# A change to a kernel

A Trainium2 kernel in raw Bass. Each change is traced through the code before it is run; then its result is given, and at the end why.

## The inputs

The reference program's inputs, by name, type and shape:

~~~text
x: float32 [32, 64, 1024]
cond_128: float32 [32, 128]
fside_S_0: float32 [64]
L0_cond_W0: float32 [128, 128]
L0_cond_b0: float32 [128]
L0_cond_W1: float32 [128, 128]
L0_cond_b1: float32 [128]
L0_cond_W2: float32 [128, 8]
L0_cond_b2: float32 [8]
L0_cond_weight: float32 [8, 64, 64, 1]
L0_cond_bias_k: float32 [8, 64]
L0_ffn_gate_w: float32 [1024, 8]
L0_ffn_expert_w: float32 [8, 1024, 1024]
L1_cond_weight: float32 [64, 16, 9]
L1_cond_c_weight: float32 [64, 128]
L1_ffn_weight: float32 [1024, 1024]
L1_ffn_lora_A: float32 [8, 1024, 16]
L1_ffn_lora_B: float32 [8, 16, 1024]
L1_ffn_gw1: float32 [32, 1024]
L1_ffn_gb1: float32 [32]
L1_ffn_ln_gamma: float32 [32]
L1_ffn_ln_beta: float32 [32]
L1_ffn_gw2: float32 [8, 32]
L1_ffn_gb2: float32 [8]
~~~

## The kernel

This version passes the check below. Parts that the changes do not touch are left out, as marked.

~~~python
from contextlib import ExitStack
import numpy as np
import concourse.bass as bass
from concourse import mybir
ALU = mybir.AluOpType
ACT = mybir.ActivationFunctionType
AX = mybir.AxisListType
F32 = mybir.dt.float32
F32R = mybir.dt.float32r
I32 = mybir.dt.int32
U32 = mybir.dt.uint32
P = 128
B, CH, H = 32, 64, 1024
N = B * CH
NT = N // P
# ... lines 16 to 21 stand in the diff
HG = 4 * E
TAPS, PAD = 9, 4
PH = 8
CP = P // PH
CQ = CH // CP
WINS = (TAPS - 1 + PH - 1) // PH + 1
MW = (H + 2 * PAD) // PH
MC = H // PH // P
# ... lines 30 to 32 left out
TG = NT // TQ
LN_EPS = 1e-5
QUAD = 4
QP = P // QUAD
SPARE = 640
EARLY_UPS = 11
LOADED = [2, 3, 4, 5, 6, 7]
G_AT, L_AT, R_AT = 0, 2 * E, 4 * E
QO = CH // QUAD
CREDIT, DMA_CREDIT = 1, 16
G1W = E * R + HG
def columns(widths):
    at, out = 0, {}
# ... lines 46 to 49 left out
CA, CA_W = columns([("emb", B), ("w0", P), ("w1", P), ("w2", K8), ("b0", 1), ("b1", 1), ("b2", K8), ("ident", P),
# ... lines 51 to 53 left out
class Chain:
    def __init__(self, eng, sem, base=0):
        self.eng, self.sem, self.base, self.n = eng, sem, base, 0
    def add(self, ins):
        ins.then_inc(self.sem, 1)
        self.n += 1
        return self.n
    def wait(self, n=None):
        self.eng.wait_ge(self.sem, self.base + (self.n if n is None else n))
    def link(self, ins):
        self.add(ins)
        self.wait()
ROW_OF = np.arange(P).reshape(2 * CQ, CP).T.reshape(-1)
def build(nc, x, x_t, kern, x_ph, consts_a, consts_b, expert_w, conv_w, down_w, lora_b, out):
    ctx = ExitStack()
    with ctx:
        def sb(name, shape, dt=F32):
            return ctx.enter_context(nc.sbuf_tensor(name, shape, dt))
        def sem(name):
            return ctx.enter_context(nc.semaphore(name))
        def dram(name, shape, dt=F32):
# ... lines 75 to 81 stand in the diff
        conv_sb = sb("conv_sb", [P, WINS, CQ, P])
        down_sb = sb("down_sb", [P, HC, G1W])
        def c(name, rows=P):
            a, b = CA[name]
            return ca[0:rows, a:b]
# ... lines 87 to 89 left out
        with nc.sbuf_tensor("weights_1", [P, 2, HC, H], F32R) as weights_1:
            pass
        res = sb("res", [P, NT, H])
        weights = [sb("weights_0", [P, 2, HC, H], F32R), weights_1]
# ... lines 94 to 106 left out
        def row(i, n=1):
            return work[:, i * H:(i + n) * H]
        x_sb = [res[:, t, :] for t in range(NT)]
        xt_pair = [row(2 * p, 2).rearrange("p (j k m) -> p k j m", j=2, k=HC) for p in range(2)]
        c0_sb = [row(4), row(5)]
        kern_sb = row(4, 2).rearrange("p (o i) -> p o i", o=QO)
        oh_lo = row(7)[:, 0:4 * P].rearrange("p (m n) -> p m n", m=4)
        oh_hi = row(7)[:, 4 * P:8 * P].rearrange("p (m n) -> p m n", m=4)
        raw = [row(i) for i in range(4)]
        yo = row(5)
        xg = row(4)
        yg = [row(0, 2).rearrange("p (k n) -> p k n", k=2),
              row(2, 2).rearrange("p (k n) -> p k n", k=2)]
        c1_rows = [row(n).rearrange("p (c m) -> p c m", c=HC) for n in (4, 0, 2)]
        down_all = row(6, 2).rearrange("p (t n) -> p t n", t=NT)
        x_first = [row(6), row(7)]
        lora_sb = row(1)
# ... lines 124 to 130 stand in the diff
        ctxb = sb("ctxb", [P, B, CH])
        early = ctxb[:, :, :].rearrange("p n o -> p (n o)")
        sel = early[:, 0:2 * NT * E].rearrange("p (t e) -> p t e", e=E)
        cmp = early[:, 2 * P:2 * P + E * (NT - 1)].rearrange("p (e t) -> p e t", e=E)
# ... lines 135 to 139 left out
        with nc.sbuf_tensor("first_out", [P, H], F32) as first_out:
# ... lines 141 to 146 left out
        at_e = sb("at_e", [B, K8])
        at_s = sb("at_s", [B, 1])
        at_r = sb("at_r", [B, 1])
# ... lines 150 to 156 stand in the diff
        gsum = sb("gsum", [P, E])
        aggb = sb("aggb", [P, NT])
        g_sb = sb("g_sb", [P, 2 * E])
# ... lines 160 to 164 left out
        pos_s = sb("pos_s", [P, 4], I32)
        lo_i = sb("lo_i", [P, 4], I32)
        hi_i = sb("hi_i", [P, 4], I32)
        lo_f = sb("lo_f", [P, 4])
        hi_f = sb("hi_f", [P, 4])
        idx_all = sb("idx_all", [P, P], I32)
# ... lines 171 to 173 left out
        pos_all = sb("pos_all", [P, NT * 2], I32)
        tl = sb("tl", [P, E])
        cumf = sb("cumf", [P, E + 1])
        cum = sb("cum", [P, E + 1], I32)
        cnt = sb("cnt", [P, E + 1], I32)
        dump = rk[:, 0, :, :].rearrange("p k e -> p (k e)")
        near_f = sb("near_f", [P, 1])
        near = sb("near", [P, 1], I32)
        wd = sb("wd", [P, NT])
        we = sb("we", [P, NT])
# ... lines 184 to 189 stand in the diff
        st = sb("st", [P, 6])
        mv = sb("mv", [P, 2])
        ve = sb("ve", [P, 1])
# ... lines 193 to 201 left out
        mx2_all = row(5)[:, 2 * NT:4 * NT].rearrange("p (t k) -> p t k", k=2)
        oh_all = row(5)[:, 4 * P:4 * P + 2 * NT * E].rearrange("p (t k e) -> p t k e", t=NT, k=2)
# ... lines 204 to 219 left out
        s_raw = [sem(f"s_raw_{j}") for j in range(4)]
        s_hi = sem("s_hi")
        s_lo = sem("s_lo")
# ... lines 223 to 241 left out
        s_cst = [sem(f"s_cst_{j}") for j in range(2)]
# ... lines 243 to 264 left out
        s_y0 = sem("s_y0")
        s_y1 = sem("s_y1")
        s_pad = sem("s_pad")
# ... lines 268 to 272 left out
        s_x1f = sem("s_x1f")
        s_x1h = sem("s_x1h")
        s_home = sem("s_home")
# ... lines 276 to 281 stand in the diff
        s_lora = sem("s_lora")
        s_cv = sem("s_cv")
        s_c1 = sem("s_c1")
# ... lines 285 to 304 left out
        s_ul = sem("s_ul")
        s_up = sem("s_up")
        s_fin = sem("s_fin")
# ... lines 308 to 323 stand in the diff
            rows = slice(b * CH, (b + 1) * CH)
            to = bd[rows, :, :].rearrange("i t (c b u) -> i t c b u", b=2, u=CQ)[:, :, g * QUAD:(g + 1) * QUAD, b, :]
            made = bank[g][rows, :].rearrange("i (c u t b) -> i t c u b", u=CQ, t=NT, b=2)[:, :, :, :, b]
            return to, made
        def c1_of(t):
            return c1_rows[max(t - (NT - 3), 0)] if isinstance(t, int) else c1_rows[0]
        def parts(t):
            return (l_hi2, l_lo2) if isinstance(t, int) and t == NT - 2 else (l_hi, l_lo)
        def result(t):
            if isinstance(t, int):
                return res[:, t - 1, :] if t > 0 else first_out[:, :]
            return res[:, bass.ds(t - 1, 1), :].rearrange("p o n -> p (o n)")
        def wait_apart(eng, sem_, value):
            eng.wait_ge(sem_, value)
            eng.sem_inc(s_apart, 1)
        @program.sync
        def _(sp):
            mlp = CA["ident"][1]
            sp.dma_start(ca[:, 0:mlp], consts_a[:, 0:mlp]).then_inc(s_mlp, 16)
            def load_x(t):
                sp.dma_start(x_sb[t], x[tile_rows(t), :]).then_inc(s_x[t], 16)
            def load_raw0(k):
                sp.dma_start(raw0[k % 2], expert_w[0, k, :, :]).then_inc(s_raw0[k % 2], 16)
            load_x(0)
            sp.dma_start(ca[:, mlp:CA_W], consts_a[:, mlp:CA_W]).then_inc(s_const, 16)
# ... lines 349 to 355 stand in the diff
            for t in range(2, NT):
                load_x(t)
                if t in (3, 5):
                    load_raw0((t - 3) // 2)
            for it in range(NT // 2):
                if it + 2 in LOADED:
                    sp.wait_ge(s_g, (it + 1) * QUAD)
                    n = LOADED.index(it + 2)
                    sp.dma_start(row(it % 2 * 2, 2), x_t[tile_rows(n), :]).then_inc(s_xtl[it % 2], 16)
                for j in range(2):
                    sp.wait_ge(s_cev[j], 2 * (it + 1))
                    sp.dma_start(c0_d[tile_rows(it * 2 + j), :], c0_sb[j]).then_inc(s_cst[j], 16)
# ... lines 368 to 375 stand in the diff
            sp.wait_ge(s_xg, 16)
            load_raw(bass.ds(1, 1), 0)
# ... lines 378 to 388 stand in the diff
                sp.wait_ge(s_ctxd, 16)
                sp.wait_ge(s_pall, 1)
# ... lines 391 to 415 stand in the diff
                for q in range(PH):
                    a = q // (PH // 2)
                    sp.dma_start(x1p[j][q * CP:(q + 1) * CP, :, :, a:a + MW - 1].rearrange("c b u w -> c (b u) w"),
                                  rows[:, q * P:(q + 1) * P]).then_inc(s_rel[j], 16)
            def rearrange(at, j, x1, free):
                wait_apart(sp, s_x1, x1)
                wait_apart(sp, s_cv, free)
                spread_phases(res[:, bass.ds(at, 1), :].rearrange("p o n -> p (o n)"), j)
            for j in range(2):
                sp.wait_ge(s_x1f, j + 1)
                spread_phases(x_first[j], j)
            total = sp.value_load(cum[0:1, E:E + 1], min_val=E, max_val=SLOTS)
# ... lines 428 to 430 left out
            with sp.Fori(1, NT // 2 - 1) as i:
                at = [sp.snap(i * 2 + j) for j in range(2)]
# ... lines 433 to 442 left out
            def store(t, cols):
                to = out[tile_rows(t), cols].rearrange("(m c) n -> c m n", c=CP)
                sp.dma_start(to, result(t)[:, cols]).then_inc(s_out, 16)
# ... lines 446 to 450 left out
            for t in range(EARLY_UPS, NT - 1):
                sp.wait_ge(s_fin, 2 * (t + 1))
                store(t, slice(0, H))
            sp.wait_ge(s_me1, NT + CREDIT)
            store(NT - 1, slice(HALF, H))
            sp.wait_ge(s_out, 16 * (NT + 1))
        @program.gpsimd
        def _(pool):
# ... lines 459 to 462 left out
            pool.memset(cumf[:, 0:1], 0.0).then_inc(s_init, 1)
            pool.wait_ge(s_ids, 1)
            for j in range(2):
                pool.wait_ge(s_cst[j], 16 * (NT // 2) + DMA_CREDIT)
# ... lines 467 to 478 stand in the diff
            def fetch_slots(e, start):
                first = pool.value_load(cum[0:1, bass.ds(e, 1)], min_val=0, max_val=SLOTS)
                count = pool.value_load(cnt[0:1, bass.ds(e, 1)], min_val=1, max_val=NT)
                with pool.Fori(start, count) as t:
                    g = first + t
                    pool.tensor_copy(idx[:, :], idx_all[:, bass.ds(pool.snap(e * NT + t), 1)]).then_inc(s_idx, 1)
                    wait_apart(pool, s_idx, g)
                    wait_apart(pool, s_tb, g + CREDIT)
                    gather()
# ... lines 488 to 495 stand in the diff
            pool.wait_ge(s_lo, (E + 1) * HC)
            def take_places(t, j):
                pool.tensor_copy(pos_c[j][:, :], pos_all[:, bass.ds(t * 2, 2)]).then_inc(s_pc, 1)
                wait_apart(pool, s_pc, t + 1)
            def fetch(j):
                for k in range(2):
                    pool.indirect_dma_start(yg[j][:, k, :], None, y_d,
# ... lines 503 to 508 stand in the diff
            fetch(0)
            second = pool.value_load(near[0:1, 0:1], min_val=E, max_val=SLOTS)
            wait_apart(pool, s_y0, second * 16 + DMA_CREDIT)
            wait_apart(pool, s_y1, second * 16 + DMA_CREDIT)
            fetch(1)
            pool.wait_ge(s_x1f, 2)
            take_places(2, 0)
            take_places(3, 1)
            total = pool.value_load(cum[0:1, E:E + 1], min_val=E, max_val=SLOTS)
            wait_apart(pool, s_y0, total * 16 + DMA_CREDIT)
            wait_apart(pool, s_y1, total * 16 + DMA_CREDIT)
            fetch(0)
            fetch(1)
            with pool.Fori(2, NT // 2) as i:
# ... lines 523 to 527 left out
        def _(act):
# ... lines 529 to 538 left out
            def take_turned(it, n):
# ... lines 540 to 542 left out
                if it >= 2 and n == 0:
                    act.wait_ge(s_g, (it - 1) * QUAD)
                j, h = divmod(n, 2)
                act.activation(xt_pair[it % 2][:, 4 * h:4 * h + 4, j, :],
                               bank[4][:, :].rearrange("p (k m) -> p k m", k=4), ACT.Copy).then_inc(s_xt, 1)
            def take_c0(it, j):
                act.wait_ge(s_c[j], it + 1)
                act.wait_ge(s_cst[j], it * 16 + DMA_CREDIT)
# ... lines 551 to 554 left out
            def round0(k):
                act.wait_ge(s_raw0[k % 2], (k // 2 + 1) * 16)
                act.activation(w_hi[0][:, k, :], raw0[k % 2], ACT.Copy).then_inc(s_hi, 1)
# ... lines 558 to 560 left out
            for g in range(QUAD // 2, QUAD):
                for b in range(2):
                    act.activation(*block(g, b), ACT.Copy).then_inc(s_bda, 1)
# ... lines 564 to 566 left out
            for it in range(NT // 2):
                last = it == NT // 2 - 1
# ... lines 569 to 576 left out
            def round_a(g):
                act.wait_ge(s_ta, g + 1)
                act.wait_ge(s_fa, g)
                act.activation(l_hi[:, 0:4, :], bank[2][:, :].rearrange("p (c m) -> p c m", c=4), ACT.Copy).then_inc(s_ha, 1)
            def round_b(g):
                act.wait_ge(s_tb, g + 1 + CREDIT)
                act.wait_ge(s_h1, g)
                act.activation(l_hi[:, 4:8, :], bank[3][:, :].rearrange("p (c m) -> p c m", c=4), ACT.Copy).then_inc(s_hb, 1)
            def round_w(e, odd, half):
                for k in range(HC // 2):
                    act.wait_ge(s_raw[k], e * 32 + (half + 1) * 16)
                    act.activation(w_hi[1 - odd][:, half * (HC // 2) + k, :], raw[k], ACT.Copy).then_inc(s_hi, 1)
            round_a(0)
            round_b(0)
# ... lines 591 to 598 stand in the diff
                act.wait_ge(s_y0, g * 16 + DMA_CREDIT)
                act.activation(yo[:, 0:HALF], bank[0][:, :], ACT.Copy).then_inc(s_e0, 1)
                act.wait_ge(s_e0, g + 1 + CREDIT)
                act.dma_start(y_d[rows, 0:HALF], yo[:, 0:HALF]).then_inc(s_y0, 16)
                round_a(g + 1)
                round_b(g + 1)
                act.wait_ge(s_y1, g * 16 + DMA_CREDIT)
                act.activation(yo[:, HALF:H], bank[1][:, :], ACT.Copy).then_inc(s_e1, 1)
                act.wait_ge(s_e1, g + 1 + CREDIT)
# ... lines 608 to 614 stand in the diff
            def round_c(t):
                act.wait_ge(s_c1, (t + 1) * 2)
                if not isinstance(t, int) or t < NT - 2:
                    act.wait_ge(s_m1, t)
                elif t == NT - 1:
                    act.wait_ge(s_m1, NT - 2)
                for h in range(2):
                    act.activation(parts(t)[0][:, h * 4:(h + 1) * 4, :], c1_of(t)[:, h * 4:(h + 1) * 4, :], ACT.Copy).then_inc(s_ch, 1)
# ... lines 623 to 627 left out
            with act.Fori(1, NT - 3) as t:
# ... lines 629 to 637 left out
            for h in range(2):
                act.activation(up_hi[:, h, :], lora_sb[:, h * HALF:(h + 1) * HALF], ACT.Copy).then_inc(s_uh, 1)
# ... lines 640 to 642 left out
            for q in range(TQ):
                act.wait_ge(s_twt, q + 1)
                act.activation(twt_hi[:, q, :], bank[4 + q][:, :], ACT.Copy).then_inc(s_th, 1)
        @program.vector
        def _(dve):
# ... lines 648 to 652 left out
            dve.tensor_scalar(at_n[:, :], at_m[:, :], -1.0, None, ALU.mult).then_inc(s_sm, 1)
            dve.wait_ge(s_const, 16)
            dve.tensor_reduce(gl[:, :], c("gate").rearrange("p (c e) -> p e c", e=E), AX.X, ALU.add).then_inc(s_gred, 1)
# ... lines 656 to 659 left out
            dve.tensor_copy(att_rep.rearrange("n (q k) -> n q k", q=QUAD)[:, :, 0:K8],
                            att[:, :].unsqueeze(1).to_broadcast([B, QUAD, K8])).then_inc(s_att, 1)
            dve.tensor_tensor(attx[:, :, :], c("ident", B)[:, 0:B].unsqueeze(2).to_broadcast([B, B, K8]),
                              att[:, :].unsqueeze(1).to_broadcast([B, B, K8]), ALU.mult).then_inc(s_attx, 1)
# ... lines 664 to 673 left out
            ch.link(dve.tensor_tensor(aggb_q, aggb_q, c("half").unsqueeze(1).to_broadcast([P, NT, 2]), ALU.mult))
            dve.tensor_reduce(aggb[:, :], aggb_q, AX.X, ALU.add).then_inc(s_aggb, 1)
# ... lines 676 to 689 left out
            def place(ch, it):
                dve.wait_ge(s_r, it + 1)
                ranks = bank[5][:, R_AT:R_AT + 2 * E].rearrange("p (j e) -> p j e", j=2)
                for k in range(2):
                    dve.tensor_tensor(rk[:, :, k, :], oh[:, :, k, :], ranks, ALU.mult).then_inc(s_rk, 1)
# ... lines 695 to 706 left out
                    dve.tensor_scalar(oh_lo[:, m, :], c("iota"), lo_f[:, m:m + 1], None, ALU.is_equal)
                    ins = dve.tensor_scalar(oh_hi[:, m, :], c("iota"), hi_f[:, m:m + 1],
                                            c("tok")[:, it * 2 + m // 2:it * 2 + m // 2 + 1], ALU.is_equal, ALU.mult)
# ... lines 710 to 735 left out
            def rest0(k):
                dve.wait_ge(s_hi, k + 1)
                dve.tensor_tensor(w_lo[0][:, k, :], raw0[k % 2], w_hi[0][:, k, :].bitcast(F32), ALU.subtract).then_inc(s_lo, 1)
# ... lines 739 to 756 left out
                rest0(k)
            dve.wait_ge(s_list, NT // 2)
            dve.tensor_copy(idx[:, :], bank[7][:, 0:1]).then_inc(s_ids, 1)
# ... lines 760 to 773 stand in the diff
                                  l_hi[:, 0:4, :].bitcast(F32), ALU.subtract).then_inc(s_la, 1)
            def rest_b(g):
                dve.wait_ge(s_hb, g + 1)
                dve.tensor_tensor(l_lo[:, 4:8, :], bank[3][:, :].rearrange("p (c m) -> p c m", c=4),
# ... lines 778 to 783 stand in the diff
            ch.link(dve.reciprocal(w_all[:, :, 0], ws[:, :]))
            ch.link(dve.tensor_scalar(near_f[:, :], tl[:, E - 1:E], 1.0, 1.0, ALU.min, ALU.add))
            ch.link(dve.tensor_tensor(near[:, :], near_f[:, :], cumf[:, E - 1:E], ALU.add))
# ... lines 787 to 794 stand in the diff
                for k in range(HC // 2):
                    at = half * (HC // 2) + k
                    dve.wait_ge(s_hi, e * HC + (HC + at + 1))
                    dve.tensor_tensor(w_lo[1 - odd][:, at, :], raw[k], w_hi[1 - odd][:, at, :].bitcast(F32),
                                      ALU.subtract).then_inc(s_lo, 1)
            def slot(g, e, odd, first):
                if first:
                    rest_w(e, odd, 0)
                rest_a(g + 1)
                rest_b(g + 1)
# ... lines 805 to 816 stand in the diff
            with dve.Fori(dve.snap(last_b + 1), second) as g:
                rest_a(g)
                rest_b(g)
            rest_w(E - 1, 1, 1)
            with dve.Fori(second, end) as g:
                rest_a(g)
                rest_b(g)
            ch = Chain(dve, s_x1h)
            for j in range(2):
                dve.wait_ge(s_xf[j], 16)
                dve.wait_ge(s_yg[j][0], 16)
                ch.link(dve.scalar_tensor_tensor(x_first[j], yg[j][:, 0, :], w_all[:, j, 0:1], x_first[j], ALU.mult, ALU.add))
                dve.wait_ge(s_yg[j][1], 16)
                dve.scalar_tensor_tensor(x_first[j], yg[j][:, 1, :], w_all[:, j, 1:2], x_first[j],
                                         ALU.mult, ALU.add).then_inc(s_x1f, 1)
            dve.wait_ge(s_late, 64)
            LC = 15
            def combine(ch, t, j, it):
                rows = res[:, bass.ds(t, 1), :].rearrange("p o n -> p (o n)")
                dve.wait_ge(s_xr[j], it * 16)
                dve.wait_ge(s_yg[j][0], (it + 1) * 16)
                w2 = w_all[:, bass.ds(t, 1), :].rearrange("p o k -> p (o k)")
                ch.link(dve.scalar_tensor_tensor(rows, yg[j][:, 0, :], w2[:, 0:1], rows,
                                                 ALU.mult, ALU.add))
                wait_apart(dve, s_yg[j][1], (it + 1) * 16)
                dve.scalar_tensor_tensor(rows, yg[j][:, 1, :], w2[:, 1:2], rows, ALU.mult, ALU.add).then_inc(s_x1, 1)
            def take_conv(t):
                at = 6 if isinstance(t, int) and t in (1, NT - 1) else 4
                out4 = c1_of(t).rearrange("p k (o b u) -> p b u k o", b=2, u=CQ)
                for b in range(2):
# ... lines 847 to 851 left out
                    dve.tensor_tensor(out4[:, b], ps, add.unsqueeze(2).to_broadcast([P, CQ, HC, CP]), ALU.add).then_inc(s_c1, 1)
# ... lines 853 to 882 left out
                ch.link(dve.tensor_tensor(ohv, c("iota")[:, 0:E].unsqueeze(1).to_broadcast([P, 2, E]),
                                          ixf2[:, :].unsqueeze(2).to_broadcast([P, 2, E]), ALU.is_equal))
# ... lines 885 to 887 left out
            def take_main(t, halves=range(2)):
                rows = res[:, bass.ds(t, 1), :].rearrange("p o (q w) -> p (o w) q", q=PH)
                to = result(t).rearrange("p (w q) -> p w q", q=PH)
# ... lines 891 to 898 left out
            def step(ch, t, j, it):
# ... lines 900 to 941 left out
            for q in range(TQ):
                rows = down_all[:, q * TG:(q + 1) * TG, :].rearrange("p t (e r) -> p (t e) r", r=R)
# ... lines 944 to 970 left out
        def _(pe):
# ... lines 972 to 985 left out
            def turn_x(it, n):
# ... lines 987 to 993 left out
                for k in range(4):
                    at = (4 * h + k) * P
                    mm = pe.transpose(bank[4][:, k * P:(k + 1) * P], x_sb[t][:, at:at + P], ident)
                mm.then_inc(s_t, 1)
            def gate_products(it):
# ... lines 999 to 1004 left out
                for k in range(HC):
                    at = k % QUAD * QP
                    mm = pe.matmul(bank[6][at:at + E, 0:2 * P], gatec[:, k, :], xt_pair[it % 2][:, k],
# ... lines 1008 to 1010 left out
            def turn_gate(it):
# ... lines 1012 to 1014 left out
                for j in range(2):
                    mm = pe.matmul(bank[5][:, G_AT + j * E:G_AT + (j + 1) * E], gt_sb[:, j * P:(j + 1) * P], c("pick"),
                                   start=True, stop=True)
                mm.then_inc(s_gg, 1)
            def mix(it, j, h):
# ... lines 1020 to 1024 left out
                mm = pe.matmul(bank[2 * j + h][:, :], bd[:, t, :], x_sb[t][:, h * HALF:(h + 1) * HALF], start=True, stop=True)
                if h == 1:
                    mm.then_inc(s_c[j], 1)
            def logits(it):
                pe.wait_ge(s_gev, it + 1)
                for j in range(2):
                    mm = pe.matmul(bank[5][:, L_AT + j * E:L_AT + (j + 1) * E], bd[:, it * 2 + j, :], g_sb[:, j * E:(j + 1) * E],
# ... lines 1032 to 1038 left out
            def lists(it, first, last):
                for m in range(4):
                    if m == 0 or last:
                        pe.wait_ge(s_hot, it + m + 1)
                    mm = pe.matmul(bank[7][:, 0:P], oh_lo[:, m, :], oh_hi[:, m, :], start=(first and m == 0), stop=(last and m == 3))
# ... lines 1044 to 1062 left out
            for o in range(QO):
                for g in range(QUAD):
                    rows = slice(g * QP, g * QP + K8)
                    mm = pe.matmul(bank[g][:, o * B:(o + 1) * B],
                                   kern_sb[rows, o, :],
                                   att_t[rows, :], start=True, stop=True)
            mm.then_inc(s_pe0, 1)
            gate_products(0)
            pe.wait_ge(s_bda, QUAD)
            pe.wait_ge(s_bdv, QUAD)
            for it in range(NT // 2):
                last = it == NT // 2 - 1
# ... lines 1075 to 1102 left out
            def transposes(g):
                pe.wait_ge(s_xg, (g + 1) * 16)
                for half, (bk, s) in enumerate(((2, s_ta), (3, s_tb))):
                    for k in range(4):
                        at = half * 4 + k
                        mm = pe.transpose(bank[bk][:, k * P:(k + 1) * P], xg[:, at * P:(at + 1) * P], ident)
                    mm.then_inc(s, 1)
            transposes(0)
            pe.wait_ge(s_cum, 1)
            def product(k, to, wh, wl, cols, more=False, left=(l_hi, l_lo)):
                for n, (a, b) in enumerate(((left[1], wh), (left[0], wh), (left[0], wl))):
                    mm = pe.matmul(to[:, :], a[:, k, :], b[:, k, cols * HALF:(cols + 1) * HALF],
                                   start=(k == 0 and n == 0), stop=(k == HC - 1 and n == 2 and not more))
                return mm
            def slot(g, e, odd, first):
                if first:
                    pe.wait_ge(s_lo, (e + 1) * HC)
                pe.wait_ge(s_e0, g + CREDIT)
                pe.wait_ge(s_la, g + 1)
                for k in range(HC):
                    if k == 4:
                        pe.wait_ge(s_lb, g + 1)
                    mm = product(k, bank[0], w_hi[odd], w_lo[odd], 0)
                mm.then_inc(s_h0, 1)
                transposes(g + 1)
                pe.wait_ge(s_e1, g + CREDIT)
                for k in range(HC):
                    mm = product(k, bank[1], w_hi[odd], w_lo[odd], 1)
# ... lines 1131 to 1137 stand in the diff
                pe.wait_ge(s_rel[j], landed)
                if free is not None:
                    pe.wait_ge(s_c1, free)
                for b in range(2):
                    for u in range(CQ):
                        for m in range(MC):
                            at = (u * MC + m) * P
                            for k in range(WINS):
                                mm = pe.matmul(bank[to + b][:, at:at + P], x1p[j][:, b, u, m * P + k:(m + 1) * P + k],
                                               conv_sb[:, k, u, :], start=(k == 0), stop=(k == WINS - 1))
                    mm.then_inc(s_cv, 1)
            def down(t):
                pe.wait_ge(s_c1, (t + 1) * 2)
                pe.wait_ge(s_g1e, t + CREDIT)
                for k in range(HC):
                    mm = pe.matmul(bank[2][:, 0:G1W], c1_of(t)[:, k, :], down_sb[:, k, :], start=(k == 0), stop=(k == HC - 1))
                mm.then_inc(s_g1, 1)
            def up(t, to, h, start):
                q, at = t // TG, (t % TG) * P
                for n, (a, b) in enumerate(((twt_lo, up_hi), (twt_hi, up_hi), (twt_hi, up_lo))):
                    mm = pe.matmul(to[:, :], a[:, q, at:at + P], b[:, h, :], start=(start and n == 0), stop=(n == 2))
                return mm
            def main(t, halves=range(2), more=False):
                for h in halves:
                    pe.wait_ge((s_me0, s_me1)[h], t + CREDIT)
                    for k in range(HC):
                        if h == 0 and k % 4 == 0:
                            pe.wait_ge(s_cl, t * 2 + k // 4 + 1)
                        mm = product(k, bank[h], w_hi[0], w_lo[0], h, more, parts(t))
                    if more:
                        mm = up(t, bank[h], h, False)
                    mm.then_inc((s_m0, s_m1)[h], 1)
            pe.wait_ge(s_pad, 4)
# ... lines 1171 to 1198 left out
            for q in range(TQ):
                pe.wait_ge(s_tw, q + 1)
                for t in range(q * TG, (q + 1) * TG):
                    mm = pe.transpose(bank[4 + q][:, (t % TG) * P:(t % TG + 1) * P], down_all[:, t, :], ident)
# ... lines 1203 to 1220 left out
def lay_out(i):
# ... lines 1222 to 1256 left out
    for qi in range(PH):
        for qo in range(PH):
            for k in range(WINS):
                tap = PH * k + (qi + PAD) % PH - qo
                if 0 <= tap < TAPS:
                    for g in range(CH // per):
                        u, at = divmod(g * per, CP)
# ... lines 1264 to 1299 left out
~~~

## The check

Each version is built for the chip and then run in the instruction-level simulator with its race detector on. The run must end, and the outputs must be finite and agree with the reference within bounds. A version can fail by a data race, a semaphore race, a deadlock, NaN or inf, wrong values, a read of memory that it has not written, or a refusal by the build. The simulator fills memory that was never written with NaN and refuses most reads of bytes that still belong to an earlier tile. The race detector takes semaphore waits and drains, with what follows from them, as order. Queue order serves between TensorE's matmuls and transposes, except in the row-tile case below; on another engine it does not order a compute instruction's write after an earlier compute instruction's read, whatever the distance. It also counts as data races, when nothing orders them, two engines on one PSUM bank and 32-partition quadrant, reads included; two matmuls from different row tiles of one tiling mode into one bank and quadrant; and two Pool instructions in which different Q7 cores both read or both write the same 16 partitions, the cores being counted from each operand's start partition. A wait on an engine's compute instruction covers its earlier compute instructions. Most reads of SBUF or PSUM bytes last written under another tensor's name are refused, padding included.

## Change 1, to the kernel above

~~~diff
--- before.py
+++ after.py
@@ -16,6 +16,8 @@
 E = 8
 K8 = 8
 SLOTS = 2 * NT + E - 1
+TAIL, PLAIN = 32, 2
+GROUPED = E - PLAIN
 HC = H // P
 HALF = H // 2
 R = 16
@@ -75,7 +77,7 @@
             return nc.dram_tensor(name, shape, dt, kind="Internal").ap()
         c0_d = dram("c0_scratch", [N, H])
         ctx_d = dram("ctx_scratch", [B, CH])
-        y_d = dram("y_scratch", [(SLOTS + 1) * P, H])
+        y_d = dram("y_scratch", [(SLOTS + 1) * P + (E - 2) * TAIL, H])
         bank = [ctx.enter_context(nc.psum_tensor(f"bank{i}", [P, 512], F32)) for i in range(8)]
         ca = sb("ca", [P, CA_W])
         cb = sb("cb", [P, CB_W])
@@ -124,7 +126,9 @@
         with nc.sbuf_tensor("twt_hi", [P, TQ, HALF], F32R) as twt_hi:
             pass
         x1p = [sb(f"x1p_{j}", [P, 2, CQ, MW]) for j in range(2)]
+        tail_xt = row(6, 2)[:, 0:GROUPED * HC * TAIL].rearrange("p (i k m) -> p i k m", i=GROUPED, k=HC)
         raw0 = [row(6), x1p[0][:, :, :, :].rearrange("p b u w -> p (b u w)")[:, 0:H]]
+        tail_x = [x1p[j][:, :, :, :].rearrange("p b u w -> p (b u w)")[:, 0:H] for j in range(2)]
         with nc.sbuf_tensor("up_hi", [P, 2, HALF], F32R) as up_hi:
             with nc.sbuf_tensor("up_lo", [P, 2, HALF], F32R) as up_lo:
                 pass
@@ -150,7 +154,7 @@
         att = sb("att", [B, K8])
         mx_all = sb("mx_all", [P, NT, 8])
         pre = sb("pre", [P, NT + 1, E])
-        sb("spare", [P, SPARE])
+        tail_out = sb("spare", [P, SPARE])[:, 0:H // QUAD]
         scratch = sb("scratch", [P, E * HG])
         attx = scratch[0:B, :].rearrange("p (n k) -> p n k", k=K8)
         att_t = sb("att_t", [P, B])
@@ -184,6 +188,10 @@
         ws = sb("ws", [P, NT])
         w_all = sb("w_all", [P, NT, 2])
         idx = sb("idx", [P, 1], I32)
+        tail_places = sb("tail_places", [P, GROUPED], I32)
+        tail_idx = sb("tail_idx", [P, 2], I32)
+        tail_f = sb("tail_f", [P, GROUPED])
+        start_f = sb("start_f", [P, E])
         ctx0 = sb("ctx0", [B, CH])
         pos_c = [sb(f"pos_c{j}", [P, 2], I32) for j in range(2)]
         hb = sb("hb", [P, HG])
@@ -276,6 +284,14 @@
         s_x1 = sem("s_x1")
         s_rel = [sem(f"s_rel_{j}") for j in range(2)]
         s_rest = sem("s_rest")
+        s_tplace = sem("s_tplace")
+        s_tidx = sem("s_tidx")
+        s_tgot = [sem(f"s_tgot_{j}") for j in range(2)]
+        s_tturn = sem("s_tturn")
+        s_txt = [sem(f"s_txt_{j}") for j in range(3)]
+        s_tprod = sem("s_tprod")
+        s_tev = sem("s_tev")
+        s_tst = sem("s_tst")
         s_ctx0 = sem("s_ctx0")
         s_ctxd = sem("s_ctxd")
         s_xf = [sem(f"s_xf_{j}") for j in range(2)]
@@ -308,16 +324,15 @@
         s_out = sem("s_out")
         tile_rows = lambda t: bass.ds(t * P, P)
         program = ctx.enter_context(nc.Block())
-        def slots(eng, body, pairs=E // 2):
-            with eng.Fori(0, pairs) as pair:
-                for odd in range(2):
-                    e = pair * 2 + odd
-                    first = eng.value_load(cum[0:1, bass.ds(e, 1)], min_val=0, max_val=SLOTS - 1)
-                    end = eng.value_load(cum[0:1, bass.ds(e + 1, 1)], min_val=1, max_val=SLOTS)
-                    second = eng.snap(first + 1)
-                    body(first, e, odd, True)
-                    with eng.Fori(second, end) as g:
-                        body(g, e, odd, False)
+        def one_expert(eng, body, e, odd):
+            first = eng.value_load(cum[0:1, bass.ds(e, 1)], min_val=0, max_val=SLOTS - 1)
+            end = eng.value_load(cum[0:1, bass.ds(e + 1, 1)], min_val=1, max_val=SLOTS)
+            second = eng.snap(first + 1)
+            body(first, e, odd, True)
+            with eng.Fori(second, end) as g:
+                body(g, e, odd, False)
+        def places(e):
+            return max(e - 1, 0) * TAIL if isinstance(e, int) else e * TAIL - TAIL
         def turned(it):
             return it - sum(n < it for n in LOADED)
         def block(g, b):
@@ -349,7 +364,7 @@
             load_x(1)
             for g in range(QUAD):
                 sp.dma_start(kern_sb[g * QP:g * QP + K8, :, :], kern[g, :, :].rearrange("k (o i) -> k o i", o=QO)).then_inc(s_kern, 16)
-            for credited in (s_y0, s_y1, s_cst[0], s_cst[1]):
+            for credited in (s_y0, s_y1, s_tst, s_cst[0], s_cst[1]):
                 sp.sem_inc(credited, DMA_CREDIT)
             for credited in (s_e0, s_e1, s_tb, s_g1e, s_me0, s_me1, s_a2):
                 sp.sem_inc(credited, CREDIT)
@@ -368,8 +383,10 @@
                 if 1 <= it < HC - 1:
                     sp.wait_ge(s_lo, it)
                     load_raw0(it + 1)
-            def load_raw(e, half):
+            def load_raw(e, half, free=None):
                 for k in range(HC // 2):
+                    if free is not None:
+                        sp.wait_ge(s_lo, free + (k + 1))
                     sp.dma_start(raw[k], expert_w[e, half * (HC // 2) + k, :, :].rearrange("o p n -> p (o n)")).then_inc(s_raw[k], 16)
             for j in range(2):
                 sp.wait_ge(s_c[j], NT // 2)
@@ -378,11 +395,18 @@
             for j in range(2):
                 sp.wait_ge(s_cst[j], 16 * (NT // 2) + DMA_CREDIT)
             sp.wait_ge(s_cum, 1)
+            sp.wait_ge(s_tplace, 1)
+            for q in range(QUAD):
+                n = len(range(q, GROUPED, QUAD))
+                sp.dma_start(tail_idx[q * TAIL:(q + 1) * TAIL, 0:n],
+                             tail_places[0:TAIL, bass.ds(q, n, step=QUAD)]).then_inc(s_tidx, 16)
             def late_loads():
                 sp.wait_ge(s_mlp, 16)
                 sp.wait_ge(s_const, 16)
                 with sp.Fori(sp.snap(sp.value_load(cum[0:1, E - 1:E], min_val=E - 1, max_val=SLOTS - 1) + 1), SLOTS + 1) as g:
-                    sp.dma_start(y_d[bass.ds(sp.snap(g * P), P), :], ca[:, 0:H]).then_inc(s_rest, 16)
+                    sp.dma_start(y_d[bass.ds(sp.snap(g * P + (E - 2) * TAIL), P), :], ca[:, 0:H]).then_inc(s_rest, 16)
+                behind = sp.value_load(cum[0:1, PLAIN:PLAIN + 1], min_val=PLAIN, max_val=SLOTS)
+                sp.dma_start(y_d[bass.ds(sp.snap(behind * P), TAIL), :], ca[0:TAIL, 0:H]).then_inc(s_rest, 16)
                 sp.dma_start(cb[:, :], consts_b).then_inc(s_late, 16)
                 sp.dma_start(conv_sb[:, :, :, :], conv_w).then_inc(s_late, 16)
                 sp.dma_start(down_sb[:, :, :], down_w).then_inc(s_late, 16)
@@ -391,25 +415,29 @@
                 sp.dma_start(ctxb[:, :, :].rearrange("p n o -> p (n o)"),
                              ctx_d.rearrange("(z n) o -> z (n o)", z=1).to_broadcast([P, B * CH])).then_inc(s_late, 16)
                 unused = sp.value_load(cnt[0:1, E:E + 1], min_val=1, max_val=SLOTS)
-                wait_apart(sp, s_rest, unused * 16)
-                for j in range(2):
-                    sp.dma_start(x_first[j], x_ph[tile_rows(j), :]).then_inc(s_xf[j], 16)
-            def expert(e, last, between=None):
+                wait_apart(sp, s_rest, unused * 16 + 16)
+            def expert(e, first, last, between=None):
                 nxt = bass.ds(sp.snap(e * 1 + 1), 1)
                 nxt2 = None if last else bass.ds(sp.snap(e * 1 + 2), 1)
-                sp.wait_ge(s_lo, (e + 1) * HC + HC // 2)
-                load_raw(nxt, 1)
+                if not first and not last:
+                    wait_apart(sp, s_tprod, e * 2 - 1)
+                load_raw(nxt, 1, (e + 1) * HC)
                 if between is not None:
                     between()
                 if not last:
-                    sp.wait_ge(s_lo, (e + 1) * HC + HC)
-                    load_raw(nxt2, 0)
+                    if not first:
+                        wait_apart(sp, s_tprod, e * 2)
+                    load_raw(nxt2, 0, (e + 1) * HC + HC // 2)
+            def first_rows():
+                sp.wait_ge(s_tprod, 2 * GROUPED)
+                for j in range(2):
+                    sp.dma_start(x_first[j], x_ph[tile_rows(j), :]).then_inc(s_xf[j], 16)
             with sp.Fori(0, 1) as e:
-                expert(e, False, late_loads)
+                expert(e, True, False, late_loads)
             with sp.Fori(1, E - 1) as e:
-                expert(e, False)
+                expert(e, False, False)
             with sp.Fori(E - 1, E) as e:
-                expert(e, True)
+                expert(e, False, True, first_rows)
             def load_res(t, at, j):
                 sp.dma_start(res[:, bass.ds(at, 1), :].rearrange("p o n -> p (o n)"), x_ph[bass.ds(t, P), :]).then_inc(s_xr[j], 16)
             def spread_phases(rows, j):
@@ -467,12 +495,6 @@
             def gather():
                 pool.indirect_dma_start(xg, None, c0_d, bass.IndirectOffsetOnAxis(ap=idx[:, 0:1], axis=0)).then_inc(s_xg, 16)
             gather()
-            pool.wait_ge(s_lo, HC)
-            for j in range(2):
-                pool.memset(x1p[j][0:P // 2, :, :, MW - 1:MW], 0.0).then_inc(s_pad, 1)
-                pool.wait_ge(s_pad, 2 * j + 1)
-                pool.memset(x1p[j][P // 2:P, :, :, 0:1], 0.0).then_inc(s_pad, 1)
-                pool.wait_ge(s_pad, 2 * j + 2)
             pool.wait_ge(s_xg, 16)
             pool.wait_ge(s_ids, 2)
             pool.wait_ge(s_cum, 1)
@@ -488,8 +510,20 @@
                     wait_apart(pool, s_xg, (g + 1) * 16)
             with pool.Fori(0, 1) as e:
                 fetch_slots(e, 1)
+            pool.wait_ge(s_lo, HC)
+            pool.wait_ge(s_tidx, 16 * QUAD)
+            for j in range(2):
+                rows = min(GROUPED - j * QUAD, QUAD) * TAIL
+                pool.indirect_dma_start(tail_x[j][0:rows, :], None, c0_d,
+                                        bass.IndirectOffsetOnAxis(ap=tail_idx[0:rows, j:j + 1], axis=0)).then_inc(s_tgot[j], 16)
             with pool.Fori(1, E) as e:
                 fetch_slots(e, 0)
+            pool.wait_ge(s_tturn, 3)
+            for j in range(2):
+                pool.memset(x1p[j][0:P // 2, :, :, MW - 1:MW], 0.0).then_inc(s_pad, 1)
+                pool.wait_ge(s_pad, 2 * j + 1)
+                pool.memset(x1p[j][P // 2:P, :, :, 0:1], 0.0).then_inc(s_pad, 1)
+                pool.wait_ge(s_pad, 2 * j + 2)
             pool.indirect_dma_start(dump, None, c0_d.rearrange("n (a b) -> (n a) b", b=16),
                                     bass.IndirectOffsetOnAxis(ap=idx[:, 0:1], axis=0)).then_inc(s_xg, 16)
             pool.wait_ge(s_pall, 1)
@@ -503,6 +537,7 @@
                                             bass.IndirectOffsetOnAxis(ap=pos_c[j][:, k:k + 1], axis=0)).then_inc(s_yg[j][k], 16)
             take_places(0, 0)
             take_places(1, 1)
+            pool.wait_ge(s_tst, 16 * GROUPED + DMA_CREDIT)
             begun = pool.value_load(cum[0:1, E - 1:E], min_val=E - 1, max_val=SLOTS - 1)
             wait_apart(pool, s_y0, (begun + 1) * 16 + DMA_CREDIT)
             wait_apart(pool, s_y1, (begun + 1) * 16 + DMA_CREDIT)
@@ -591,8 +626,16 @@
             act.wait_ge(s_wd, 1)
             act.activation(we[:, :], wd[:, :], ACT.Exp).then_inc(s_we, 1)
             act.wait_ge(s_cum, 1)
+            def take_tail(e):
+                act.wait_ge(s_tprod, e * 2)
+                act.wait_ge(s_tst, e * 16)
+                act.activation(tail_out, bank[4][:, 0:H // QUAD], ACT.Copy).then_inc(s_tev, 1)
+                wait_apart(act, s_tev, e)
+                behind = act.value_load(cum[0:1, bass.ds(e + 2, 1)], min_val=PLAIN, max_val=SLOTS)
+                rows = bass.ds(act.snap(behind * P + e * TAIL), TAIL)
+                act.dma_start(y_d[rows, :].rearrange("r (g n) -> g r n", g=QUAD), tail_out).then_inc(s_tst, 16)
             def slot(g, e, odd, first):
-                rows = bass.ds(act.snap(g * P), P)
+                rows = bass.ds(act.snap(g * P + places(e)), P)
                 if first:
                     round_w(e, odd, 0)
                 act.wait_ge(s_h0, g + 1)
@@ -608,7 +651,16 @@
                 act.dma_start(y_d[rows, HALF:H], yo[:, HALF:H]).then_inc(s_y1, 16)
                 if first:
                     round_w(e, odd, 1)
-            slots(act, slot)
+                    if not isinstance(e, int):
+                        take_tail(e)
+            one_expert(act, slot, 0, 0)
+            act.wait_ge(s_tturn, 2)
+            act.activation(tail_xt[:, 0:QUAD, 0:HC // 2, :], bank[4][:, :].rearrange("p (k i m) -> p i k m", k=HC // 2, i=QUAD),
+                           ACT.Copy).then_inc(s_txt[1], 1)
+            with act.Fori(0, GROUPED // 2) as pair:
+                for odd in (1, 0):
+                    one_expert(act, slot, pair * 2 + 2 - odd, odd)
+            one_expert(act, slot, E - 1, 1)
             act.wait_ge(s_x1f, 2)
             for j in range(2):
                 act.activation(res[:, j, :], x_first[j], ACT.Copy).then_inc(s_home, 1)
@@ -760,14 +812,25 @@
             dve.tensor_copy(idx_all[:, :], bank[7][:, 0:P]).then_inc(s_ids, 1)
             ch = Chain(dve, s_chB)
             dve.wait_ge(s_cnt, 1)
-            ch.link(dve.tensor_tensor(cmp[:, :, :], bank[4][:, 0:E].unsqueeze(2).to_broadcast([P, E, NT - 1]),
-                                      c("thr").unsqueeze(1).to_broadcast([P, E, NT - 1]), ALU.is_gt))
+            ch.add(dve.tensor_tensor(cmp[:, 0:PLAIN, :], bank[4][:, 0:PLAIN].unsqueeze(2).to_broadcast([P, PLAIN, NT - 1]),
+                                     c("thr").unsqueeze(1).to_broadcast([P, PLAIN, NT - 1]), ALU.is_gt))
+            ch.link(dve.scalar_tensor_tensor(cmp[:, PLAIN:E, :], bank[4][:, PLAIN:E].unsqueeze(2).to_broadcast([P, GROUPED, NT - 1]),
+                                             float(-TAIL), c("thr").unsqueeze(1).to_broadcast([P, GROUPED, NT - 1]),
+                                             ALU.add, ALU.is_gt))
             ch.link(dve.tensor_reduce(tl[:, :], cmp[:, :, :], AX.X, ALU.add))
             for e in range(E):
                 ch.link(dve.scalar_tensor_tensor(cumf[:, e + 1:e + 2], tl[:, e:e + 1], 1.0, cumf[:, e:e + 1], ALU.add, ALU.add))
             ch.add(dve.tensor_scalar(cnt[:, 0:E], tl[:, :], 1.0, None, ALU.add))
             ch.link(dve.tensor_scalar(cnt[:, E:E + 1], cumf[:, E - 1:E], -1.0, float(SLOTS), ALU.mult, ALU.add))
             dve.tensor_copy(cum[:, :], cumf[:, :]).then_inc(s_cum, 1)
+            def tail_lists():
+                after = cmp[:, PLAIN:E, :]
+                lists = bank[7][:, 0:P].rearrange("p (e t) -> p e t", e=E)[:, PLAIN:E, 1:NT]
+                ch.link(dve.tensor_tensor(after, c("iota")[:, 0:NT - 1].unsqueeze(1).to_broadcast([P, GROUPED, NT - 1]),
+                                          tl[:, PLAIN:E].unsqueeze(2).to_broadcast([P, GROUPED, NT - 1]), ALU.is_equal))
+                ch.link(dve.tensor_tensor(after, after, lists, ALU.mult))
+                ch.link(dve.tensor_reduce(tail_f[:, :], after, AX.X, ALU.add))
+                dve.tensor_copy(tail_places[:, :], tail_f[:, :]).then_inc(s_tplace, 1)
             def rest_a(g):
                 dve.wait_ge(s_ha, g + 1)
                 dve.tensor_tensor(l_lo[:, 0:4, :], bank[2][:, :].rearrange("p (c m) -> p c m", c=4),
@@ -778,6 +841,7 @@
                                   l_hi[:, 4:8, :].bitcast(F32), ALU.subtract).then_inc(s_lb, 1)
             rest_a(0)
             rest_b(0)
+            tail_lists()
             dve.tensor_tensor(wd[:, :], mx_all[:, :, 1], mx_all[:, :, 0], ALU.subtract).then_inc(s_wd, 1)
             dve.wait_ge(s_we, 1)
             ch.link(dve.tensor_scalar(ws[:, :], we[:, :], 1.0, None, ALU.add))
@@ -787,8 +851,10 @@
             ch.link(dve.tensor_tensor(w_all[:, :, 1], we[:, :], w_all[:, :, 0], ALU.mult))
             ch.link(dve.tensor_tensor(sel[:, :, :], c("iota")[:, 0:E].unsqueeze(1).to_broadcast([P, 2 * NT, E]),
                                       ix_all[:, :].unsqueeze(2).to_broadcast([P, 2 * NT, E]), ALU.is_equal))
+            ch.link(dve.tensor_scalar(start_f[:, :], c("iota")[:, 0:E], -1.0, 0.0, ALU.add, ALU.max))
+            ch.link(dve.scalar_tensor_tensor(start_f[:, :], start_f[:, :], TAIL / P, cumf[:, 0:E], ALU.mult, ALU.add))
             ch.link(dve.tensor_tensor(sel[:, :, :], sel[:, :, :],
-                                      cumf[:, 0:E].unsqueeze(1).to_broadcast([P, 2 * NT, E]), ALU.mult))
+                                      start_f[:, :].unsqueeze(1).to_broadcast([P, 2 * NT, E]), ALU.mult))
             ch.link(dve.tensor_reduce(base_f[:, :], sel[:, :, :], AX.X, ALU.add))
             dve.scalar_tensor_tensor(pos_all[:, :], base_f[:, :], float(P), rank_all[:, :], ALU.mult, ALU.add).then_inc(s_pall, 1)
             def rest_w(e, odd, half):
@@ -805,12 +871,16 @@
                 if first:
                     rest_w(e, odd, 1)
             dve.wait_ge(s_lo, HC)
-            slots(dve, slot, E // 2 - 1)
-            last_a = dve.value_load(cum[0:1, E - 2:E - 1], min_val=0, max_val=SLOTS - 1)
+            one_expert(dve, slot, 0, 0)
+            dve.wait_ge(s_tturn, 1)
+            dve.tensor_copy(tail_xt[:, QUAD:GROUPED, :, :], bank[6][:, :].rearrange("p (k i m) -> p i k m", k=HC, i=GROUPED - QUAD)).then_inc(s_txt[0], 1)
+            dve.wait_ge(s_tturn, 3)
+            dve.tensor_copy(tail_xt[:, 0:QUAD, HC // 2:HC, :],
+                            bank[5][:, :].rearrange("p (k i m) -> p i k m", k=HC // 2, i=QUAD)).then_inc(s_txt[2], 1)
+            with dve.Fori(0, GROUPED // 2) as pair:
+                for odd in (1, 0):
+                    one_expert(dve, slot, pair * 2 + 2 - odd, odd)
             last_b = dve.value_load(cum[0:1, E - 1:E], min_val=1, max_val=SLOTS - 1)
-            slot(last_a, E - 2, 0, True)
-            with dve.Fori(dve.snap(last_a + 1), last_b) as g:
-                slot(g, E - 2, 0, False)
             second = dve.value_load(near[0:1, 0:1], min_val=E, max_val=SLOTS)
             end = dve.value_load(cum[0:1, E:E + 1], min_val=E, max_val=SLOTS)
             rest_w(E - 1, 1, 0)
@@ -1131,7 +1201,41 @@
                     if k == 3:
                         mm.then_inc(s_fa, 1)
                 mm.then_inc(s_h1, 1)
-            slots(pe, slot)
+            def turn_tails():
+                pe.wait_ge(s_tgot[1], 16)
+                rows = (GROUPED - QUAD) * TAIL
+                for k in range(HC):
+                    mm = pe.transpose(bank[6][:, k * rows:(k + 1) * rows], tail_x[1][0:rows, k * P:(k + 1) * P], ca[0:rows, CA["ident"][0]:CA["ident"][0] + rows])
+                mm.then_inc(s_tturn, 1)
+                pe.wait_ge(s_tgot[0], 16)
+                for k in range(HC):
+                    mm = pe.transpose(bank[4 + k // 4][:, k % 4 * P:(k % 4 + 1) * P], tail_x[0][:, k * P:(k + 1) * P], ident)
+                    if k % 4 == 3:
+                        mm.then_inc(s_tturn, 1)
+            def tail(e, half):
+                if e == PLAIN and half == 0:
+                    for turned_in in s_txt:
+                        pe.wait_ge(turned_in, 1)
+                elif half == 0:
+                    pe.wait_ge(s_tev, e - PLAIN)
+                for n in range(HC // 2):
+                    k = half * (HC // 2) + n
+                    pe.wait_ge(s_raw[n], (e - 1) * 32 + (half + 1) * 16)
+                    for g in range(QUAD):
+                        mm = pe.matmul(bank[4][g * TAIL:(g + 1) * TAIL, 0:H // QUAD], tail_xt[:, e - PLAIN, k, :],
+                                       raw[n][:, g * (H // QUAD):(g + 1) * (H // QUAD)], start=(k == 0), stop=(k == HC - 1))
+                mm.then_inc(s_tprod, 1)
+            def experts_slot(g, e, odd, first):
+                tailed = first and PLAIN <= e + 1 < E
+                if tailed:
+                    tail(e + 1, 0)
+                slot(g, e, odd, first)
+                if tailed:
+                    tail(e + 1, 1)
+            one_expert(pe, experts_slot, 0, 0)
+            turn_tails()
+            for e in range(1, E):
+                one_expert(pe, experts_slot, e, e % 2)
             total = pe.value_load(cum[0:1, E:E + 1], min_val=E, max_val=SLOTS)
             pe.wait_ge(s_late, 64)
             def conv(j, landed, free, to=4):
~~~

### Trace

1. The hunks in order.
- Constants: `TAIL, PLAIN = 32, 2`, `GROUPED` = 6. `y_d` grows by 192 rows.
- Views: `tail_xt` over rows 6 and 7, `tail_x[j]` over `x1p[j]`, `tail_out` in `spare`. Four small tensors and 11 semaphores are new.
- `slots` becomes `one_expert`; `places` is added; `s_tst` gets a credit of 16.
- SP: `load_raw` with per-buffer `free`, four `tail_idx` DMAs, a shifted fill, a 32-row fill, `s_tprod` waits, `x_first` loads moved later.
- Pool: two tail gathers, memsets moved behind `s_tturn` 3, a wait on `s_tst`.
- ACT: `take_tail`, one copy into `tail_xt`, loops over experts 1..6.
- DVE: new `cmp`, `tail_lists`, `start_f`, two copies into `tail_xt`.
- PE: `turn_tails` in banks 4, 5, 6, `tail` in bank 4, experts 1..7 unrolled.

2. Row arithmetic of `y_d`. Expert e >= 1 starts at cum[e]*128 + (e-1)*32; expert 0 at 0. `take_tail(e)` stores expert e+1's tail at cum[e+2]*128 + e*32, just where expert e+1's slots end. Expert e+2 starts 32 rows later. For e = 6 the tail starts at cum[8]*128 + 192, at most SLOTS*128 + 192, inside `(SLOTS + 1) * P + 192`. The gap at cum[2]*128 is filled by `behind`. The positions agree: `start_f` = max(e-1,0)*0.25 + cumf, times 128, exact in fp32.

3. Does a token fall outside? `tl` counts thresholds below count-32, so, with thresholds of 128 apiece as the slot arithmetic implies, tl+1 slots and 32 tail rows cover the count. `tail_lists` picks list column tl+1: `iota == tl` against `lists[..., 1:NT]`. With tl = 15 nothing matches and index 0 is gathered harmlessly. Values are right.

4. `tail_idx`: q=0 copies places 0,4; q=1 copies 1,5; q=2 and 3 copy one each. Column 1 is written on partitions 0..63, and the second gather reads `rows` = 2*32 = 64. All four DMAs are covered by `s_tidx, 16 * QUAD`. Their source waits for `s_tplace`. No unwritten byte is read.

5. `tail_lists` works in `cmp`, which sits in `ctxb`. The `ctxb` load waits for `s_pall`, later on DVE. `cmp` was last read by the linked reduce. Its only PSUM input is bank 7. The first `ch.add` in `cmp` is covered by the following link's wait.

6. Is `x1p` free for the gathers? `raw0[1]` lies in `x1p[0]`; Pool waits `s_lo, HC`, after every `rest0`. The memsets wait for `s_tturn` 3, after PE's transposes, which waited for both `s_tgot`. `spread_phases` waits on `s_x1f`, which needs `s_xf`, whose loads wait `s_tprod, 12`. `MW` = 129, so columns 128 and 0 still come from the memsets.

7. `tail_xt`: 6*8*32 = 1536 of 2048 floats. Earlier users are `raw0[0]` and the one-hot rows. ACT and DVE write only after `s_tturn`, behind PE's list matmuls and, through Pool, behind `s_lo` 8. PE's first `tail` waits for all three `s_txt`. The next writer, `x_first`, waits `s_tprod` 12. Ordered on both sides.

8. Layout after transposes: `tail_x[1]` gives [128,64] at k*64 in bank 6, 512 columns, read as (k i m) with i=2. `tail_x[0]` gives k 0..3 in bank 4 and 4..7 in bank 5, read as (k i m) with i=4. The 64-row identity slice matches K=64, and that bank gets no K=128 write in this group.

9. The tail matmuls write `bank[4][g*32:(g+1)*32, 0:256]`. Four groups are open in one bank. The Trainium skill's PSUM page says clearing is per bank and quadrant, so each group's `start` at k=0 touches only its own quadrant. All use K=128, so there is one row position. Stationary [128,32] and moving [128,256] are both F32 and legal.

10. Raw buffers get a new reader, PE. Overwriting half 0 of expert e+1 needs `s_tprod` = 2(e-1)+1 = 2e-1; half 1 needs 2e. SP waits exactly those. At e=0 the data is expert 1 and at e=7 expert 8, neither read by `tail`. Per-buffer waits (e+1)*8+k+1 and (e+1)*8+4+k+1 match DVE's counts. PE waits `s_raw[n]` at (e-1)*32 + 16 or 32, matching ACT's value for the same load.

11. Can it lock? At PE e=1, `tail(2,0)` needs raw half 0 of expert 2, loaded by SP at e=0 after `s_lo` 13..16, made in expert 0's first slot. `tail(2,1)` comes after `slot`; it needs half 1, for which SP needs `s_tprod` 1 and `s_lo` 17..20. DVE makes those in expert 1's first slot before waiting for any later tail. ACT's `take_tail(1)` waits `s_tprod` 2, and PE needs nothing from ACT beyond work already done. A middle trip, e=4: SP waits 7 then 8, and PE's `tail(5,0)` waits `s_tev` 3, given by `take_tail(3)`. The last, e=6: `tail(7,·)` gives 11 and 12. No cycle.

12. Start of the grouping: PE's last slot of expert 0 needs the gather of expert 1's first slot, which Pool issues after `s_tidx`. SP's copies need only `s_tplace`, after `rest_b(0)`, and PE has already made `transposes(0)`. The cycle suspected here does not exist.

13. `s_tst`: credit 16; waits 16, 32, ... 96 before each store, each needing all earlier DMAs whole. Pool waits 112. Bank 4's last read is before `s_tev` 6; conv reaches bank 4 through `s_rel`, `s_x1f`, `s_yg` and Pool's `s_tst`.

14. `tail_out` aliases `first_out`, which `take_main(0)` writes after the conv chain, past `s_tst` 112. The store pairs a [4,32,256] destination with [128,256]; the kernel's `store` does the same kind of thing with "c m n", and element order (g r) matches.

15. Fill versus tails: expert 7's tail and later slots overlap the fill. SP waits `s_rest` at unused*16+16; the loop makes SLOTS-cum[7] DMAs plus one, equal. Only then does it load the raw data of expert 2 that ACT needs. `yg` over rows 0..3 follows Pool's `s_lo` 72, behind SP's reloads, which wait for PE.

16. DVE and ACT parity: pair*2+2-odd gives 1,2,...,6 with odd 1,0; expert 7 follows with odd 1. Slot order is as before. The SBUF total and register counts cannot be formed from the printed lines; growth is under a few hundred bytes plus padding. Any fixed counts on `s_chB` elsewhere stand in left-out lines.

17. Weighing: no fault was found. The riskiest new access is PE reading `raw[n]` as SP reloads it, closed by `wait_apart(sp, s_tprod, e * 2 - 1)` and its twin. What remains is builder limits on space or registers. The forecast is a pass.

Verdict before the run: it passes the check (chance of passing: 80 in 100).

### Result

The version was refused by the build.

~~~text
ValueError: Your last dimension for tail_places ap.ap=[[6, 32], [4, 2]] isn't contiguous! This results in O(n) DMAs for 1 element each. Fix or silence with `dma_start(..., allow_slow_non_contiguous=True)` or `with nc.allow_non_contiguous_dma(reason=...)`, which add [1, 1] padding
  line 1401, in kernel: build(nc, *args, out)
  line 354, in build: @program.sync
  line 401, in _: sp.dma_start(tail_idx[q * TAIL:(q + 1) * TAIL, 0:n],
~~~

## Trying a fix

The build refuses a DMA of the SP loop `for q in range(QUAD)`. Line 401 is its `sp.dma_start` into `tail_idx`; lines 1401 and 354 only lead there. `ap=[[6, 32], [4, 2]]` is `tail_places[0:TAIL, bass.ds(q, n, step=QUAD)]`: rows of `GROUPED` = 6 elements over 32 partitions, then 2 elements 4 apart. Step 4 checked which places arrive, not that the last dimension must be contiguous. The change's `step=QUAD` set this off, for q = 0 first and q = 1 likewise. A repair can supply place q in one column and place q + 4 in another of quadrant q, through unit steps. Copying places q to 5 into columns 0 to 5 - q does so: place q lands in column 0, place q + 4 in column 4. `tail_idx` becomes 6 wide and the gathers read column `j * QUAD`. DVE's lines and all counts stay. The other printed new DMAs have contiguous last dimensions.

~~~diff
--- before.py
+++ after.py
@@ -190,5 +190,5 @@
         idx = sb("idx", [P, 1], I32)
         tail_places = sb("tail_places", [P, GROUPED], I32)
-        tail_idx = sb("tail_idx", [P, 2], I32)
+        tail_idx = sb("tail_idx", [P, GROUPED], I32)
         tail_f = sb("tail_f", [P, GROUPED])
         start_f = sb("start_f", [P, E])
@@ -398,7 +398,7 @@
             sp.wait_ge(s_tplace, 1)
             for q in range(QUAD):
-                n = len(range(q, GROUPED, QUAD))
+                n = GROUPED - q
                 sp.dma_start(tail_idx[q * TAIL:(q + 1) * TAIL, 0:n],
-                             tail_places[0:TAIL, bass.ds(q, n, step=QUAD)]).then_inc(s_tidx, 16)
+                             tail_places[0:TAIL, q:GROUPED]).then_inc(s_tidx, 16)
             def late_loads():
                 sp.wait_ge(s_mlp, 16)
@@ -516,5 +516,5 @@
                 rows = min(GROUPED - j * QUAD, QUAD) * TAIL
                 pool.indirect_dma_start(tail_x[j][0:rows, :], None, c0_d,
-                                        bass.IndirectOffsetOnAxis(ap=tail_idx[0:rows, j:j + 1], axis=0)).then_inc(s_tgot[j], 16)
+                                        bass.IndirectOffsetOnAxis(ap=tail_idx[0:rows, j * QUAD:j * QUAD + 1], axis=0)).then_inc(s_tgot[j], 16)
             with pool.Fori(1, E) as e:
                 fetch_slots(e, 0)
~~~

Each copy now runs over 6, 5, 4 or 3 adjacent elements on both sides, so the refusal cannot recur there. Column 0 is written in all four quadrants and column 4 in quadrants 0 and 1, which is all that the gathers read. There are still four DMAs, so `16 * QUAD` holds. `tail_idx` grows by 16 bytes a partition. The main risk is a second fault behind the build's refusal, in space, registers or ordering, since nothing of the change has run yet. Chance of passing: 66 in 100.

The patched version passed the check.

The build accepts the patched version and the check passes, though it was not run on a chip. The patch cures the fault: it changes the operands instead of silencing the message, and it adds no wait. It gives up nothing of the change; columns 1 to 3 and 5 of `tail_idx` receive places that no gather reads. The wider tensor and the new column were tested only together.

## Why change 1 failed

The deciding rule is that here the build refuses a plain DMA operand whose last dimension is strided, unless the slow form is explicitly allowed. The refusal comes from the build. The Trainium skill's DMA page gives the reason: such a dimension lowers to one descriptor per element and should be rearranged. Before the change neither tensor nor these four copies existed.

On a chip. The build refuses this version, so no program exists and nothing reaches a chip.

The trace in hindsight. Step 4 stopped too early. It visited the very copies ("q=0 copies places 0,4; q=1 copies 1,5"), checked who writes the bytes and what waits cover them, and never wrote out the access pattern as step and count. Places 0 and 4 being 4 elements apart already shows the last step. `step=QUAD` is printed, and the DMA page warns about this form.

Step 14 looked at the `y_d` store only for its pairing of shapes and element order; its innermost runs of 256 are contiguous, so it stands. Step 17 confined the builder's risk to space and registers, leaving out operand form. The mapping in step 4 survives in the patched version, where quadrant q still gets places q and, for q = 0 and 1, q + 4. The passing run is consistent with it and with the waits and bank use of steps 9 to 13, which the patch leaves alone.

To carry over. When a change adds a `dma_start` with a stepped slice or a rearranged view, write both access patterns as [step, count] and require that the last dimension is not strided, unless the non-contiguous form is explicitly allowed. Do this for tiny index copies too.
